# A change to a kernel

A Trainium2 kernel in raw Bass. Each change is traced through the code before it is run; then its result is given, and at the end why.

## The inputs

From the reference program:

~~~python
kernel_name = 'mk_seq_postln_d2_jaxref_r8_37ae21'
~~~

The reference program's inputs, by name, type and shape:

~~~text
L0_attn_x: float32 [4, 1024, 128]
L0_attn_t: float32 [512, 128]
L0_ffn_w_shared_in: float32 [128, 256]
L0_ffn_w_shared_out: float32 [128, 128]
L0_ffn_w1_shared: float32 [128, 256]
L0_ffn_w2: float32 [8, 128, 128]
L0_ffn_w_gate: float32 [128, 8]
L0_ffn_gate_bias: float32 [8]
L1_attn_phazor: float32 [128, 2]
L1_attn_phazor_init: float32 [128, 2]
L1_attn_last_conv_re: float32 [128]
L1_attn_last_conv_im: float32 [128]
L1_ffn_w_shared_in: float32 [128, 256]
L1_ffn_w_shared_out: float32 [128, 128]
L1_ffn_w1_shared: float32 [128, 256]
L1_ffn_w2: float32 [8, 128, 128]
L1_ffn_w_gate: float32 [128, 8]
L1_ffn_gate_bias: float32 [8]
~~~

## The kernel

This version passes the check below. Parts that the changes do not touch are left out, as marked.

~~~python
import numpy as np
import concourse.bass as bass
from concourse import mybir
from contextlib import ExitStack
F32 = mybir.dt.float32
ALU = mybir.AluOpType
ACT = mybir.ActivationFunctionType
AX = mybir.AxisListType
ADD, SUB, MUL = ALU.add, ALU.subtract, ALU.mult
P = 128
BATCH, TIME = 4, 1024
TAPS = 512
CHUNKS = TIME // P
WIDE = BATCH * P
HALF = WIDE // 2
GROUP = 512
TILES = GROUP // P
EXPERTS = 8
HALF_EXPERTS = EXPERTS // 2
EPS = 1e-5
# ... lines 21 to 23 left out
ROOT = float(np.sqrt(3.0) / 2)
ROOT_P = float(1.0 / np.sqrt(P))
GROUPS = 2 * BATCH
UNITS = 2 * GROUPS
ROUTES = 2 * BATCH
NT = 2 * TILES
LAST = UNITS - 1
PARTS = 2
PART_AT = [0, TILES - 1, TILES]
LOGITS = NT * EXPERTS
STRIP = 32
# ... lines 35 to 38 left out
def forward_matrices():
    m = np.zeros((BLOCKS, 4, P, P))
    n2, k2 = np.arange(P)[:, None], np.arange(P)[None, :]
    q_scale = {1: -1, 2: -ROOT, 3: -1, 4: -ROOT, 5: -1}
    for k1 in range(1, 6):
        angle = -2 * np.pi * (k1 + 12 * k2) * n2 / FFT
        c, s, q = np.cos(angle), np.sin(angle), q_scale[k1]
        m[k1] = c, -q * s, s, q * c
    j = np.arange(64)[None, :]
    at0, at6 = -2 * np.pi * 12 * j * n2 / FFT, -2 * np.pi * (6 + 12 * j) * n2 / FFT
    c0, s0, c6, s6 = np.cos(at0), np.sin(at0), np.cos(at6), np.sin(at6)
    s0[:, 0] = np.cos(np.pi * n2[:, 0])
    m[0] = np.hstack([c0, s0]), np.hstack([s0, c0]), np.hstack([c6, s6]), np.hstack([s6, c6])
    return m.astype(np.float32)
def inverse_matrices():
    m = np.zeros((BLOCKS, 4, P, P))
    n2, k2 = np.arange(P)[None, :], np.arange(P)[:, None]
    s_scale = {1: 1, 2: ROOT, 3: -1, 4: ROOT, 5: 1}
    for k1 in range(1, 6):
        angle = 2 * np.pi * (k1 + 12 * k2) * n2 / FFT
        c, s, q = np.cos(angle) * 2 / FFT, np.sin(angle) * 2 / FFT, s_scale[k1]
        m[k1] = c, -s, -s * q, -c * q
    j = np.arange(64)[:, None]
    at0, at6 = 2 * np.pi * 12 * j * n2 / FFT, 2 * np.pi * (6 + 12 * j) * n2 / FFT
    c0, s0, c6, s6 = (f(at) * 2 / FFT for at in (at0, at6) for f in (np.cos, np.sin))
    m[0] = np.vstack([c0, -c0]), np.vstack([-s0, -s0]), np.vstack([c6, -c6]), np.vstack([-s6, -s6])
    m[0, 0, 0] /= 2
    m[0, 0, 64] = np.cos(np.pi * n2[0]) / FFT
    return m.astype(np.float32)
LOADED = 14
FWD_PARTS = [(0, 4), (4, 8), (8, LOADED)]
FWD_SLOT = {3: (0, 1, 1, 14), 1: (2, 3, 3, 15), 5: (4, 5, 5, 16), 2: (6, 17, 7, 18), 4: (8, 19, 9, 20), 0: (10, 11, 12, 13)}
INV_SLOT = {3: (0, 1, 14, 0), 1: (2, 3, 3, 15), 5: (4, 5, 5, 16), 2: (6, 7, 17, 18), 4: (8, 9, 19, 20), 0: (10, 11, 12, 13)}
def loaded(matrices, slots):
    m = np.zeros((P, LOADED, P), np.float32)
# ... lines 74 to 78 left out
def constants():
    return {
        "fwd": loaded(forward_matrices(), FWD_SLOT),
        "inv": loaded(inverse_matrices(), INV_SLOT),
        "ident": np.eye(P, dtype=np.float32),
        "rank": np.tile(np.arange(EXPERTS, 0, -1, dtype=np.float32), (P, 1, 1)),
# ... lines 85 to 97 left out
X_PARTS = [(0, 4), (4, 7), (7, 8)]
# ... lines 99 to 102 left out
SUMMED = [2, 4]
# ... lines 104 to 112 left out
BANKS = [5, 3]
# ... lines 114 to 119 left out
def channel_turns():
    order = [(1, 0), (1, 1), (1, 2), (1, 3)]
    for n in range(UNITS):
        for k in NEXT_TURN.get(n, ()):
            order.append((1, k))
        if 0 <= n - 2 < GROUPS:
            order.append((2, n - 2))
        if 0 <= n - 4 < GROUPS:
# ... lines 128 to 132 left out
def build(nc, d, out):
    ctx = ExitStack()
    with ctx:
        def sb(name, shape, dt=F32):
            return ctx.enter_context(nc.sbuf_tensor(name, shape, dt))
        def sem(name):
            return ctx.enter_context(nc.semaphore(name))
# ... lines 140 to 144 left out
        def home(n, first=0, count=TILES):
            return y_at(n % GROUPS // 2, n % 2 * TILES + first, count)
# ... lines 147 to 151 left out
        def tile_at(half, at, other=None):
            area = (first, second)[half][:, 0:10240].rearrange("p (i c) -> p i c", c=HALF)
            return area[:, at] if other is None else area[:, at:other + 1:other - at]
        flat = [blocks(a[:, 0:10240], 40, HALF) for a in (first, second)]
        u = [[[f[2 * k + i] for i in range(2)] for k in range(BLOCKS)] for f in flat]
        FWD_AT = {name: 12 + i for i, name in enumerate((
# ... lines 158 to 172 left out
        h_shared = blocks(first[:, 9216:10240], 2, GROUP)
        drive = [blocks(second[:, i * 1024:1024 + i * 1024], 2, GROUP) for i in range(2)]
# ... lines 175 to 178 left out
        hs = (blocks(third[:, 0:3072], 6, GROUP) + blocks(third[:, 6144:8704], 5, GROUP) + blocks(hs_more[:], 2, GROUP)
# ... lines 180 to 182 left out
        UNITY = {1.0: ident[:], -1.0: filt[:, 0], 0.5: filt[:, 1], -0.5: filt[:, 2]}
        w_sin = [sb(f"w_sin{l}", [P, 2 * P]) for l in range(2)]
        w_rin = [sb(f"w_rin{l}", [P, 2 * P]) for l in range(2)]
        w_out = [sb(f"w_out{l}", [P, 1 + EXPERTS, P]) for l in range(2)]
# ... lines 187 to 190 left out
        xT = [sb(f"xT{k}", [P, GROUP]) for k in range(GROUPS)]
# ... lines 192 to 196 left out
        ssq, ve, rs = ([sb(f"{n}{i}", [P, TILES]) for i in range(2)] for n in ("ssq", "ve", "rs"))
# ... lines 198 to 202 left out
        eps = sb("eps", [P, NT])
        half_neg, half_pos = sb("half_neg", [P, NT]), sb("half_pos", [P, 1])
# ... lines 205 to 211 left out
        factor = [xT[GROUPS - 2][:], xT[GROUPS - 1][:]]
        def table_tmp(j):
            return xT[4][:, 0:1 << j], xT[5][:, 0:1 << j]
        ps = [ctx.enter_context(nc.psum_tensor(f"ps{i}", [P, GROUP], F32)) for i in range(8)]
# ... lines 216 to 218 left out
        idle_rows = xT[GROUPS - 1][:, 0:HALF]
        last_y = [ps[4], ps[5]]
# ... lines 221 to 228 left out
        gates = nc.dram_tensor("gates", (ROUTES, 2 * EXPERTS * TILES, P), F32).ap()
        x_loaded = [[sem(f"x_loaded{h}_{n}") for n in range(len(X_PARTS))] for h in range(2)]
        t_loaded, param_loaded = sem("t_loaded"), sem("param_loaded")
        fwd_loaded = [sem(f"fwd_loaded{i}") for i in range(3)]
        fwd_made, inv_made = sem("fwd_made"), sem("inv_made")
        inv_loaded, const_loaded = sem("inv_loaded"), sem("const_loaded")
        weights_loaded = [sem(f"weights_loaded{l}") for l in range(2)]
        set_up, padded, rows_set = sem("set_up"), sem("padded"), sem("rows_set")
        tab_sums, factored = sem("tab_sums"), sem("factored")
        dve_t, fwd_step = sem("dve_t"), [sem(f"fwd_step{h}") for h in range(2)]
        unity_made, sums_done, sums_kept = sem("unity_made"), sem("sums_done"), sem("sums_kept")
        t_block, x_block, t_kept = sem("t_block"), sem("x_block"), sem("t_kept")
        products, spectra, z_block, z_kept = sem("products"), sem("spectra"), sem("z_block"), sem("z_kept")
        dve_inv, pool_inv = [sem(f"dve_inv{h}") for h in range(2)], sem("pool_inv")
        inv_scaled = sem("inv_scaled")
        pool_col, pool_tab, act_tab = sem("pool_col"), sem("pool_tab"), sem("act_tab")
        dve_ln1, pool_ln1 = sem("dve_ln1"), sem("pool_ln1")
        normed1 = [sem(f"normed1_{k}") for k in range(GROUPS)]
        mean_found, centred = sem("mean_found"), sem("centred")
        ch_ready, ch_copied = sem("ch_ready"), sem("ch_copied")
        logits_done, logits_kept, logits_turned = sem("logits_done"), sem("logits_kept"), sem("logits_turned")
        dve_gate, exp_done = sem("dve_gate"), sem("exp_done")
        gate_turned, gate_copied = sem("gate_turned"), sem("gate_copied")
        gate_written = [sem(f"gate_written{i}") for i in range(2)]
        spread_done = [[sem(f"spread_done{i}_{part}") for part in range(2)] for i in range(2)]
# ... lines 254 to 259 stand in the diff
        stored = sem("stored")
        out_dram = out.rearrange("b (g n p) c -> p b g n c", p=P, g=2)
        def load_x(engine, half, part):
            lo, hi = X_PARTS[part]
            target = xy[:, half, lo:hi].rearrange("p n c -> p (n c)")
            if part == 2:
                target = tile_at(half, FWD_AT["x3"])
            source = d["L0_attn_x"][:, half, lo:hi].rearrange("p n c -> p (n c)")
            engine.dma_start(target, source).then_inc(x_loaded[half][part], 16)
        def load_fwd(engine, part):
            lo, hi = FWD_PARTS[part]
            engine.dma_start(fwd[:, lo:hi], d["fwd"][:, lo:hi]).then_inc(fwd_loaded[part], 16)
        T_KEPT = 2 * (BLOCKS - 1) + 1
        def spectra_after(half, i):
            return 2 * ((BLOCKS - 1) * half + i + 1)
        def x_turn(n):
            return CH_TURN[(1, n) if n < GROUPS else (3, n - GROUPS)] + 1
        SMALL_STEPS = 2 + 4 * (DOUBLINGS - 1) + 6 * SMALL_TABLES
        TABLES = DOUBLINGS - SMALL_TABLES
        block = ctx.enter_context(nc.Block())
        @block.sync
        def _(sp):
            sp.dma_start(t_in, d["L0_attn_t"]).then_inc(t_loaded, 16)
            load_fwd(sp, 0)
            for part in range(len(X_PARTS)):
# ... lines 285 to 292 left out
            for l in range(2):
# ... lines 294 to 296 left out
                sp.dma_start(w_out[l][:, 0], d[name + "w_shared_out"]).then_inc(weights_loaded[l], 16)
                sp.dma_start(w_out[l][:, 1:], d[name + "w2"].rearrange("e h c -> h e c")).then_inc(weights_loaded[l], 16)
# ... lines 299 to 303 left out
            def write_gates(r):
                sp.wait_ge(gate_copied, r + 1)
                batches = ROUTES_OF[r]
                target = gates[batches[0]:batches[-1] + 1].rearrange("r a c -> (r a) c")
                sp.dma_start(target, gateT[r % 2][0:len(batches) * NT * EXPERTS]).then_inc(gate_written[r % 2], 16)
            def spread_part(n, r, g, part):
                first_row = (2 * g + part) * HALF_EXPERTS * TILES
                rows = gates[r, first_row:first_row + HALF_EXPERTS * TILES].rearrange("a c -> (a c)")
                target = wbc[n % 2][:, part * HALF_EXPERTS:(part + 1) * HALF_EXPERTS]
                sp.dma_start(target.rearrange("p e c -> p (e c)"), rows.partition_broadcast(P)).then_inc(
# ... lines 314 to 324 left out
            def store(n):
                sp.wait_ge(normed, n + 1)
                b, g = (n - GROUPS) // 2, n % 2
                sp.dma_start(out_dram[:, b, g], home(n)).then_inc(stored, 16)
# ... lines 329 to 332 left out
            for n in range(UNITS):
# ... lines 334 to 339 left out
                if n - 1 >= GROUPS:
                    store(n - 1)
            sp.wait_ge(normed, LAST + 1)
            sp.dma_start(out_dram[:, BATCH - 1, 1, 0:PART_AT[1]], home(LAST, 0, PART_AT[1])).then_inc(stored, 16)
            sp.wait_ge(stored, 16 * (GROUPS - 1 + PARTS))
        @block.tensor
        def _(pe):
            mm = nc.tensor.matmul
            def filter_block(i):
# ... lines 349 to 352 left out
                for o in range(2):
                    for q in range(2):
                        if k == 0:
                            last_ = mm(t_ps[i % 2][:, (2 * o + q) * P:(2 * o + q + 1) * P], fwd[:, FWD_SLOT[0][2 * q + o], :],
                                       t_u[:, 0, q, :], start=True, stop=True)
                        else:
                            last_ = mm(t_ps[i % 2][:, o * P:(o + 1) * P], fwd[:, FWD_SLOT[k][2 * o + q], :], t_u[:, k, q, :],
                                       start=(q == 0), stop=(q == 1))
                last_.then_inc(t_block, 1)
# ... lines 362 to 372 left out
            def transform_block(half, kind, i, between=None):
                k, turn = ORDER[i], TURNS[half].index((kind, i))
                bank_free(half, turn)
                if kind == "f":
# ... lines 377 to 380 left out
                    matrices, slots, source, done = fwd, FWD_SLOT[k], u[half][k], x_block
                else:
# ... lines 383 to 386 left out
                    matrices, slots, source, done = inv, INV_SLOT[k], spec[half][k], z_block
                for o in range(2):
                    target = banks[half][turn % BANKS[half]][:, o * HALF:(o + 1) * HALF]
                    if k == 0 and kind == "f":
                        last_ = mm(target, matrices[:, slots[2 * o], :], source[o], start=True, stop=True)
                        continue
                    for q in range(2):
                        rows = prod[i % 2][q][:, o * HALF:(o + 1) * HALF] if k == 0 else source[q]
                        last_ = mm(target, matrices[:, slots[2 * o + q], :], rows, start=(q == 0), stop=(q == 1))
                    if o == 0 and between:
                        between()
                last_.then_inc(done, 1)
            def add_rows(k, between=None):
                for o, terms in enumerate(ROW_SUMS[k]):
                    for n, (name, factor_) in enumerate(terms):
                        rows = xy[:, 1, X_ORDER.index(7)] if name == "x7" else tile_at(1, FWD_AT[name])
                        last_ = mm(ps[SUMMED.index(k)][:, o * HALF:(o + 1) * HALF], UNITY[factor_], rows,
# ... lines 404 to 406 left out
                last_.then_inc(sums_done, 1)
            def channels(norm, k):
# ... lines 409 to 411 left out
                elif norm == 2:
                    pe.wait_ge(normed, k + 1)
                else:
                    pe.wait_ge(normed3, k + 1)
                if turn:
                    pe.wait_ge(ch_copied, turn)
                for t in range(TILES):
                    last_ = nc.tensor.transpose(to_ch[:, t * P:(t + 1) * P], home(k, t, 1).rearrange("p t c -> p (t c)"), ident[:])
                last_.then_inc(ch_ready, 1)
            def tokens3(m):
                pe.wait_ge(subbed, m + 1)
                if m:
                    pe.wait_ge(normed3, m)
                for t in range(TILES):
                    last_ = nc.tensor.transpose(to_tok3[:, t * P:(t + 1) * P], zT[m % 2][:, t * P:(t + 1) * P], ident[:])
                last_.then_inc(z_ready, 1)
            def logits(r):
# ... lines 429 to 434 left out
                for j in range(STRIPS):
                    x = xT[2 * (r % BATCH) + j // 2]
                    last_ = mm(r_strips[STRIP * j:STRIP * (j + 1)], w_gate[l][:],
                               x[:, j % 2 * STRIP_TOKENS:(j % 2 + 1) * STRIP_TOKENS], start=True, stop=True)
                last_.then_inc(logits_done, 1)
            def turn_logits(r):
                pe.wait_ge(logits_kept, r + 1)
                for h in range(2):
                    last_ = nc.tensor.transpose(r_turned[r][:, h * P:(h + 1) * P], logit_rows[:, h * P:(h + 1) * P], ident[:])
                last_.then_inc(logits_turned, 1)
# ... lines 445 to 449 left out
            def shared_gate(n):
                l, x = n // GROUPS, xT[n % GROUPS]
# ... lines 452 to 456 left out
                mm(gate_ps[:], w_sin[l][:, 0:P], x[:], start=True, stop=True).then_inc(gate_done, 1)
            def shared_up(n):
                l, x = n // GROUPS, xT[n % GROUPS]
                if n:
                    pe.wait_ge(h_done, 2 * n - 1)
                else:
                    pe.wait_ge(sums_kept, len(SUMMED))
                mm(shared_ps[:], w_sin[l][:, P:2 * P], x[:], start=True, stop=True).then_inc(up_done, 1)
            def hidden_shared(n):
                shared_gate(n)
                shared_up(n)
            def routed_gate(n):
                l, x = n // GROUPS, xT[n % GROUPS]
                pe.wait_ge(silu_done, 2 * n + 1)
                mm(gate_ps[:], w_rin[l][:, 0:P], x[:], start=True, stop=True).then_inc(gate_done, 1)
            def routed_up(n):
                l, x = n // GROUPS, xT[n % GROUPS]
                if n == 0:
                    pe.wait_ge(dve_gate, 4)
                if n == 1:
                    pe.wait_ge(z_kept, 24)
                if n == 2:
                    pe.wait_ge(scaled, EXPERTS)
                if n >= 3:
                    pe.wait_ge(scaled, EXPERTS * n)
                mm(routed_ps(n)[:], w_rin[l][:, P:2 * P], x[:], start=True, stop=True).then_inc(up_done, 1)
# ... lines 483 to 495 stand in the diff
                l = n // GROUPS
                pe.wait_ge(centred, (l + 1) * (1 + EXPERTS))
                if n == 0:
                    pe.wait_ge(z_kept, 24)
                if n >= 2:
                    pe.wait_ge(normed, n - 1)
                if n == 1:
                    pe.wait_ge(z_kept, 24)
                pe.wait_ge(h_done, 2 * n + 1)
                for t in range(TILES):
                    last_ = tile_rows(y_ps[n % 2], n, t)
                    if t == TILES - 1:
                        last_.then_inc(y_ready, 1)
                    for act_between in between.get(t, ()):
                        act_between()
            def last_experts():
                pe.wait_ge(normed, LAST - 1)
# ... lines 513 to 520 stand in the diff
                if 2 <= n + 1 < UNITS:
                    shared_gate(n + 1)
                    if n - 1 in NEXT_TURN:
                        turn_gates(ROUTE_SLOT[n - 2])
                    shared_up(n + 1)
                if n in NEXT_TURN:
                    batch = ROUTES_OF[ROUTE_SLOT[n - 1]][0]
                    channels(1, NEXT_TURN[n][0])
                    hidden_routed(n + 1)
                    channels(1, NEXT_TURN[n][1])
                    between[0].append(lambda: logits(batch))
                    between[0].append(lambda: channels(2, n - 2))
                    between[0].append(lambda: turn_logits(batch))
                else:
                    if 0 <= n - 2 < GROUPS:
                        channels(2, n - 2)
                    if n - 1 in ROUTE_SLOT:
                        turn_logits(ROUTES_OF[ROUTE_SLOT[n - 1]][0])
                    if 2 <= n + 1 < UNITS:
                        hidden_routed(n + 1)
                if 0 <= n - 3 < GROUPS:
                    between[1].append(lambda: tokens3(n - 3))
                if 0 <= n - 4 < GROUPS:
                    between[1].append(lambda: channels(3, n - 4))
                if n - 1 in ROUTE_SLOT and n not in NEXT_TURN:
# ... lines 546 to 551 left out
                if n == LAST:
# ... lines 553 to 555 left out
            def keep_running(count):
                for _ in range(count):
                    mm(to_ch[:, 0:HALF], idle_rows[:, 0:P], idle_rows, start=True, stop=True)
# ... lines 559 to 613 left out
        def _(act):
            run = nc.scalar.activation
            act.dma_start(params[:], d["params"]).then_inc(param_loaded, 16)
            def keep_filter(i):
                k = ORDER[i]
                act.wait_ge(t_block, i + 1)
                if k == 0:
                    run(t_spec[:, 0:4], t_ps[i % 2][:].rearrange("p (a c) -> p a c", a=4), ACT.Copy).then_inc(t_kept, 1)
                    return
                at = 3 * k + 1
                run(t_spec[:, at:at + 2], t_ps[i % 2][:, 0:2 * P].rearrange("p (a c) -> p a c", a=2), ACT.Copy).then_inc(t_kept, 1)
                run(t_spec[:, at + 2], t_ps[i % 2][:, 0:P], ACT.Copy).then_inc(t_kept, 1)
            def make_forward(part):
                act.wait_ge(fwd_loaded[part], 16)
                if part == 0:
                    run(fwd[:, 14:16], fwd[:, 0:3:2], ACT.Copy, scale=-1.0).then_inc(fwd_made, 1)
                if part == 1:
                    run(fwd[:, 16], fwd[:, 4], ACT.Copy, scale=-1.0).then_inc(fwd_made, 1)
                    run(fwd[:, 17], fwd[:, 7], ACT.Copy, scale=ROOT).then_inc(fwd_made, 1)
                    run(fwd[:, 18], fwd[:, 6], ACT.Copy, scale=-ROOT).then_inc(fwd_made, 1)
                if part == 2:
                    run(fwd[:, 19], fwd[:, 9], ACT.Copy, scale=ROOT).then_inc(fwd_made, 1)
                    run(fwd[:, 20], fwd[:, 8], ACT.Copy, scale=-ROOT).then_inc(fwd_made, 1)
            def make_inverse():
                act.wait_ge(inv_loaded, 16)
                run(inv[:, 14], inv[:, 1], ACT.Copy, scale=-1.0).then_inc(inv_made, 1)
                run(inv[:, 15:17], inv[:, 2:5:2], ACT.Copy, scale=-1.0).then_inc(inv_made, 1)
                run(inv[:, 17:20:2], inv[:, 7:10:2], ACT.Copy, scale=ROOT).then_inc(inv_made, 1)
                run(inv[:, 18:21:2], inv[:, 6:9:2], ACT.Copy, scale=-ROOT).then_inc(inv_made, 1)
            def keep_inverse(half, i):
                bank = banks[half][TURNS[half].index(("i", i)) % BANKS[half]]
                act.wait_ge(z_block, 6 * half + i + 1)
                for o in range(2):
                    run(u[half][ORDER[i]][o], bank[:, o * HALF:(o + 1) * HALF], ACT.Copy).then_inc(z_kept, 1)
            def scale_differences():
                act.wait_ge(dve_inv[1], after(INV, "rm"))
                rows = tile_at(1, INV_AT["rm"], INV_AT["sm"])
                run(rows, rows, ACT.Copy, scale=ROOT).then_inc(inv_scaled, 1)
            def halve_sums():
                act.wait_ge(dve_inv[1], after(INV, "m"))
                run(tile_at(1, INV_AT["ph"], INV_AT["mh"]), tile_at(1, INV_AT["p"], INV_AT["m"]), ACT.Copy, scale=0.5).then_inc(
                    inv_scaled, 1)
            def keep_sums(k):
                n = SUMMED.index(k)
                act.wait_ge(sums_done, n + 1)
                run(tile_at(1, 2 * k, 2 * k + 1), ps[n][:].rearrange("p (i c) -> p i c", i=2), ACT.Copy).then_inc(sums_kept, 1)
            def centre_weights(l):
                act.wait_ge(weights_loaded[l], 16 * (5 + STRIPS))
                for e in range(1 + EXPERTS):
                    run(junk[e], w_out[l][:, e], ACT.Copy, scale=-1.0 / P, accum_out=w_mean[l][:, e:e + 1]).then_inc(mean_found, 1)
                for e in range(1 + EXPERTS):
                    act.wait_ge(mean_found, l * (1 + EXPERTS) + e + 1)
                    run(w_out[l][:, e], w_out[l][:, e], ACT.Identity, bias=w_mean[l][:, e:e + 1]).then_inc(centred, 1)
            def normalise1(k):
                b, g = k // 2, k % 2
                act.wait_ge(pool_ln1, (ln1_piece(k) + 1) * 2)
                for t in range(TILES):
                    chunk = g * TILES + t
                    last_ = run(y_chunk(b, chunk), y_chunk(b, chunk), ACT.Identity,
                                bias=sh1[:, b, chunk:chunk + 1], scale=rs1[:, b, chunk:chunk + 1])
                last_.then_inc(normed1[k], 1)
            def copy_channels(norm, k):
                turn = CH_TURN[(norm, k)]
                act.wait_ge(ch_ready, turn + 1)
                if norm == 2:
                    if k >= 4:
                        act.wait_ge(driven, 2 * (k - 3))
                    target = x2T[k % 4]
                else:
                    if norm == 1 and k == 4:
                        act.wait_ge(tab_sums, 2 * TABLES)
                    if norm == 1 and k == GROUPS - 2:
                        act.wait_ge(factored, 4)
                    target = xT[k][:]
                run(target, to_ch[:], ACT.Copy).then_inc(ch_copied, 1)
# ... lines 689 to 700 left out
                act.wait_ge(dve_gate, gate_steps(r) + 2 * count)
                run(expo[:, 0:count * NT], shifted[:, 0:count * NT], ACT.Exp).then_inc(exp_done, 1)
            def copy_gates(r):
                act.wait_ge(gate_turned, r + 1)
                if r >= 2:
                    act.wait_ge(gate_written[r % 2], 16 * (r // 2))
                rows = len(ROUTES_OF[r]) * NT * EXPERTS
                run(gateT[r % 2][0:rows], r_gateT[0:rows], ACT.Copy).then_inc(gate_copied, 1)
            def tile(n, t):
                return home(n, t, 1).rearrange("p t c -> p (t c)")
            def squares(n):
                act.wait_ge(summed, n + 1)
                if n >= 2:
                    act.wait_ge(pool_ve, n - 1)
                for t in range(TILES):
                    last_ = run(tile(n, t), y_ps[n % 2][:, t * P:(t + 1) * P], ACT.Square, scale=ROOT_P,
                                accum_out=ssq[n % 2][:, t:t + 1])
                last_.then_inc(squared, 1)
            def normalise(n):
                act.wait_ge(pool_rs, n + 1)
                for t in range(TILES):
                    last_ = run(tile(n, t), y_ps[n % 2][:, t * P:(t + 1) * P], ACT.Copy, scale=rs[n % 2][:, t:t + 1])
                last_.then_inc(normed, 1)
            def last_squares(part):
                act.wait_ge(summed, LAST + part + 1)
# ... lines 726 to 739 stand in the diff
                    act.wait_ge(pool_rs3, 2 * (m - 1))
                for t in range(TILES):
                    run(tile(m, t), to_tok3[:, t * P:(t + 1) * P], ACT.Copy, scale=-1.0 / P,
                        accum_out=nm3[m % 2][:, t:t + 1]).then_inc(meant3, 1)
                for t in range(TILES):
                    act.wait_ge(meant3, m * TILES + t + 1)
                    last_ = run(tile(m, t), to_tok3[:, t * P:(t + 1) * P], ACT.Square, bias=nm3[m % 2][:, t:t + 1],
                                accum_out=ssq3[m % 2][:, t:t + 1])
                last_.then_inc(squared3, 1)
            def normalise3(m):
                act.wait_ge(pool_rs3, 2 * (m + 1))
                for t in range(TILES):
                    last_ = run(tile(m, t), to_tok3[:, t * P:(t + 1) * P], ACT.Identity,
                                bias=sh3[m % 2][:, t:t + 1], scale=rs3[m % 2][:, t:t + 1])
                last_.then_inc(normed3, 1)
            def table_products(j):
                n, re, im, tmp = 1 << j, powers[:, j, 0:1], powers[:, j, 1:2], table_tmp(j)
                act.wait_ge(pool_tab, SMALL_STEPS)
                if j > SMALL_TABLES:
                    act.wait_ge(tab_sums, 2 * (j - SMALL_TABLES))
                run(cosT[:, n:2 * n], cosT[:, 0:n], ACT.Copy, scale=re).then_inc(act_tab, 1)
                run(tmp[0], sinT[:, 0:n], ACT.Copy, scale=im).then_inc(act_tab, 1)
                run(sinT[:, n:2 * n], sinT[:, 0:n], ACT.Copy, scale=re).then_inc(act_tab, 1)
                run(tmp[1], cosT[:, 0:n], ACT.Copy, scale=im).then_inc(act_tab, 1)
            def factor_products(half):
                at = slice(half * GROUP, (half + 1) * GROUP)
# ... lines 766 to 771 left out
                run(in_re[:, at], cosT[:, at], ACT.Copy, scale=phazor_init[:, 0:1]).then_inc(act_tab, 1)
                run(factor[0], sinT[:, at], ACT.Copy, scale=phazor_init[:, 1:2]).then_inc(act_tab, 1)
                run(in_im[:, at], cosT[:, at], ACT.Copy, scale=phazor_init[:, 1:2]).then_inc(act_tab, 1)
                run(factor[1], sinT[:, at], ACT.Copy, scale=phazor_init[:, 0:1]).then_inc(act_tab, 1)
            def slot(n):
# ... lines 777 to 782 left out
                else:
# ... lines 784 to 789 left out
                    if 0 <= n - 2 < GROUPS:
# ... lines 791 to 797 left out
                if 0 <= n - 4 < GROUPS:
# ... lines 799 to 803 left out
                if 0 <= n - 4 < GROUPS:
# ... lines 805 to 819 left out
                if 0 <= n - 3 < GROUPS:
# ... lines 821 to 832 left out
            for scale in (-1.0, 0.5, -0.5):
                run(UNITY[scale], ident[:], ACT.Copy, scale=scale).then_inc(unity_made, 1)
# ... lines 835 to 844 left out
            copy_channels(1, 1)
            normalise1(3)
            copy_channels(1, 2)
            keep_logits(0)
            copy_channels(1, 3)
            keep_logits(1)
            exponentials(0)
            keep_inverse(1, 0)
            silu(0, 0)
            keep_inverse(1, 1)
            silu(0, 1)
            table_products(3)
            copy_gates(0)
            keep_inverse(1, 2)
            table_products(4)
            keep_inverse(1, 3)
            scale_differences()
            table_products(5)
            keep_inverse(1, 4)
            table_products(6)
            keep_inverse(1, 5)
            silu(1, 0)
            halve_sums()
            silu(1, 1)
            table_products(7)
# ... lines 870 to 880 stand in the diff
            tt, ts_ = nc.gpsimd.tensor_tensor, nc.gpsimd.tensor_scalar
            for l in range(2):
                nc.gpsimd.memset(w_gate[l][:], 0.0).then_inc(padded, 1)
                nc.gpsimd.memset(bias[l][:], 0.0).then_inc(padded, 1)
            nc.gpsimd.memset(half_neg[:], -0.5).then_inc(set_up, 1)
            nc.gpsimd.memset(eps[:], EPS).then_inc(set_up, 1)
            nc.gpsimd.memset(half_pos[:], 0.5).then_inc(set_up, 1)
            nc.gpsimd.memset(euler[:], float(np.e)).then_inc(set_up, 1)
            nc.gpsimd.memset(cosT[:, 0:1], 1.0).then_inc(pool_tab, 1)
            nc.gpsimd.memset(sinT[:, 0:1], 0.0).then_inc(pool_tab, 1)
            zr, zi = powers[:, :, 0], powers[:, :, 1]
            def decay():
                pool.wait_ge(param_loaded, 16)
                pool.wait_ge(set_up, 4)
                tt(col[:, 0:2], phazor, phazor, MUL).then_inc(pool_col, 1)
                pool.wait_ge(pool_col, 1)
                tt(col[:, 2:3], col[:, 0:1], col[:, 1:2], ADD).then_inc(pool_col, 1)
                pool.wait_ge(pool_col, 2)
                tt(col[:, 3:4], col[:, 2:3], half_pos[:, 0:1], ALU.pow).then_inc(pool_col, 1)
                tt(col[:, 4:5], col[:, 2:3], half_neg[:, 0:1], ALU.pow).then_inc(pool_col, 1)
                pool.wait_ge(pool_col, 4)
                ts_(powers[:, 0, 0:2], phazor, col[:, 4:5], None, MUL).then_inc(pool_col, 1)
                ts_(col[:, 5:6], col[:, 3:4], -1.0, None, MUL).then_inc(pool_col, 1)
                pool.wait_ge(pool_col, 6)
                tt(col[:, 6:7], euler[:, 0:1], col[:, 5:6], ALU.pow).then_inc(pool_col, 1)
                pool.wait_ge(pool_col, 7)
            def square_power(j):
# ... lines 908 to 911 left out
                ts_(powers[:, j + 1, 1:2], re, im, 2.0, MUL, MUL).then_inc(pool_tab, 1)
                pool.wait_ge(pool_tab, 2 + 4 * j + 3)
                tt(zr[:, j + 1:j + 2], powers[:, j, 2:3], powers[:, j, 3:4], SUB).then_inc(pool_tab, 1)
            def small_table(j):
# ... lines 916 to 921 left out
                ts_(cosT[:, n:2 * n], cosT[:, 0:n], re, None, MUL).then_inc(pool_tab, 1)
                ts_(tmp[0], sinT[:, 0:n], im, None, MUL).then_inc(pool_tab, 1)
                ts_(sinT[:, n:2 * n], cosT[:, 0:n], im, None, MUL).then_inc(pool_tab, 1)
                ts_(tmp[1], sinT[:, 0:n], re, None, MUL).then_inc(pool_tab, 1)
# ... lines 926 to 933 left out
            def factor_sums(half):
                at = slice(half * GROUP, (half + 1) * GROUP)
# ... lines 936 to 953 left out
            def inverse_sums(part):
# ... lines 955 to 958 left out
                def y(n, other=None):
                    return xy[:, 1, n] if other is None else xy[:, 1, n:other + 1:other - n]
# ... lines 961 to 972 left out
                    own("f")
                    tt(at("s", "w"), at("rm", "sm"), at("uu", "f"), ADD).then_inc(pool_inv, 1)
                    tt(at("qr"), at("q"), at("r"), ADD).then_inc(pool_inv, 1)
                    tt(at("qm", "gv"), at("q", "g"), at("r", "v"), SUB).then_inc(pool_inv, 1)
                    own("qm")
                    tt(y(1, 2), at("qr", "w"), at("s", "gv"), ADD).then_inc(pool_inv, 1)
                if part == 4:
                    tt(y(4, 6), at("w", "ep"), at("gv", "aR"), SUB).then_inc(pool_inv, 1)
                    tt(y(5), at("qr"), at("s"), SUB).then_inc(pool_inv, 1)
                    tt(y(7), at("qm"), at("um"), ADD).then_inc(pool_inv, 1)
            def scale_shift1(piece):
                b, first_, count = LN1_PIECES[piece]
                at = slice(first_, first_ + count)
                pool.wait_ge(dve_ln1, ln1_steps(piece + 1))
                tt(rs1[:, b, at], ve1[:, b, at], half_neg[:, 0:count], ALU.pow).then_inc(pool_ln1, 1)
                pool.wait_ge(pool_ln1, piece * 2 + 1)
                tt(sh1[:, b, at], nm1[:, b, at], rs1[:, b, at], MUL).then_inc(pool_ln1, 1)
            def root(n):
                pool.wait_ge(squared, n + 1)
                tt(ve[n % 2][:], ssq[n % 2][:], eps[:, 0:TILES], ADD).then_inc(pool_ve, 1)
                pool.wait_ge(pool_ve, n + 1)
                if n >= 2:
                    pool.wait_ge(normed, n - 1)
                tt(rs[n % 2][:], ve[n % 2][:], half_neg[:, 0:TILES], ALU.pow).then_inc(pool_rs, 1)
# ... lines 997 to 1007 stand in the diff
                pool.wait_ge(pool_ve3, m + 1)
                if m >= 2:
                    pool.wait_ge(normed3, m - 1)
                tt(rs3[m % 2][:], ve3[m % 2][:], half_neg[:, 0:TILES], ALU.pow).then_inc(pool_rs3, 1)
                pool.wait_ge(pool_rs3, 2 * m + 1)
                tt(sh3[m % 2][:], nm3[m % 2][:], rs3[m % 2][:], MUL).then_inc(pool_rs3, 1)
            def drive_state(m):
                lo, hi = m % 2 * GROUP, (m % 2 + 1) * GROUP
                pool.wait_ge(ch_copied, CH_TURN[(2, m)] + 1)
                if m >= 2:
                    pool.wait_ge(subbed, m - 1)
                else:
                    pool.wait_ge(factored, 2 * (m + 1))
                tt(drive[0][m % 2], x2T[m % 4], in_re[:, lo:hi], MUL).then_inc(driven, 1)
                tt(drive[1][m % 2], x2T[m % 4], in_im[:, lo:hi], MUL).then_inc(driven, 1)
            def turn_state(m):
                lo, hi = m % 2 * GROUP, (m % 2 + 1) * GROUP
                pool.wait_ge(scanned, 2 * m + 2)
                tt(drive[0][m % 2], state[0][:, lo:hi], cosT[:, lo:hi], MUL).then_inc(turned, 1)
                tt(drive[1][m % 2], state[1][:, lo:hi], sinT[:, lo:hi], MUL).then_inc(turned, 1)
                pool.wait_ge(turned, 2 * m + 2)
                if m >= 2:
                    pool.wait_ge(z_ready, m - 1)
                tt(zT[m % 2], drive[0][m % 2], drive[1][m % 2], SUB).then_inc(subbed, 1)
            def slot(n):
# ... lines 1033 to 1045 left out
                if 0 <= n - 2 < GROUPS:
                    drive_state(n - 2)
                if 0 <= n - 3 < GROUPS:
                    root3(n - 3)
                if 0 <= n - 2 < GROUPS:
# ... lines 1051 to 1079 left out
            for part in range(PARTS):
                last_root(part)
        @block.vector
        def _(dve):
            tt, ts_, stt = nc.vector.tensor_tensor, nc.vector.tensor_scalar, nc.vector.scalar_tensor_tensor
            def filter_sums(piece):
# ... lines 1086 to 1089 left out
                if piece == 0:
                    dve.wait_ge(t_loaded, 16)
                    ts_(t0[0:1, :], t0[0:1, :], 1.0, None, ADD).then_inc(dve_t, 1)
# ... lines 1093 to 1174 left out
            def inverse_transform(half, part):
# ... lines 1176 to 1182 left out
                def y(n, other=None):
                    return xy[:, half, n] if other is None else xy[:, half, n:other + 1:other - n]
# ... lines 1185 to 1221 left out
            def moments1(piece):
                b, first_, count = LN1_PIECES[piece]
                at, here = slice(first_, first_ + count), slice(b * NT + first_, b * NT + first_ + count)
# ... lines 1225 to 1238 left out
                ts_(nm1[:, b, at], sums[:, :, 0], -0.5, None, MUL).then_inc(dve_ln1, 1)
                dve.wait_ge(dve_ln1, done + 2)
                stt(qm1[:, b, at], dm1[:, b, at], 0.25, dm1[:, b, at], MUL, MUL).then_inc(dve_ln1, 1)
                ts_(se1[:, b, at], sums[:, :, 1], 1.0 / P, EPS, MUL, ADD).then_inc(dve_ln1, 1)
                dve.wait_ge(dve_ln1, done + 5)
                tt(ve1[:, b, at], se1[:, b, at], qm1[:, b, at], ADD).then_inc(dve_ln1, 1)
            def best(target, source):
                nc.vector.tensor_reduce(target, source, AX.X, ALU.max).then_inc(dve_gate, 1)
            def route_first(r):
# ... lines 1248 to 1262 left out
                for i, b in enumerate(batches):
                    at = slice(i * NT, (i + 1) * NT)
# ... lines 1265 to 1309 left out
                   over_experts(all_(rtotal)).rearrange("p (g t) e -> p g t e", t=TILES), MUL).then_inc(dve_gate, 1)
            def hidden(n, kind):
                dve.wait_ge(up_done, 2 * n + kind + 1)
                dve.wait_ge(silu_done, 2 * n + kind + 1)
                if kind == 0:
                    target, up = h_shared[n % 2], shared_ps[:]
                else:
                    target = up = routed_ps(n)[:]
                tt(target, up, sil[kind], MUL).then_inc(h_done, 1)
            def scale_rows(n, between):
                dve.wait_ge(h_done, 2 * n + 2)
                rows = routed_ps(n)
                if n == 1:
                    dve.wait_ge(spectra, spectra_after(1, BLOCKS - 2))
                    dve.wait_ge(z_kept, 24)
                for e in range(EXPERTS):
                    if e % HALF_EXPERTS == 0:
                        dve.wait_ge(spread_done[n % 2][e // HALF_EXPERTS], 16 * (n // 2 + 1))
                    tt(hs[(EXPERTS * n + e) % 16], rows[:], wbc[n % 2][:, e], MUL).then_inc(scaled, 1)
                    if e in between:
                        between[e]()
            def tiles(ap):
                return ap.rearrange("p (t c) -> p t c", c=P)
            def add_input(n):
                dve.wait_ge(y_ready, n + 1)
# ... lines 1335 to 1343 stand in the diff
            def scan(m):
                lo, hi = m % 2 * GROUP, (m % 2 + 1) * GROUP
                dve.wait_ge(pool_col, 13)
                for part in range(2):
                    dve.wait_ge(driven, 2 * m + part + 1)
                    if m >= 2:
                        dve.wait_ge(turned, 2 * m - 3 + part)
                    if m % 2:
                        dve.wait_ge(scanned, 2 * m - 1 + part)
                    start = state[part][:, lo - 1:lo] if m % 2 else col[:, 10 + part:11 + part]
                    nc.vector.tensor_tensor_scan(state[part][:, lo:hi], col[:, 6:7].to_broadcast([P, GROUP]),
                                                 drive[part][m % 2], start, MUL, ADD).then_inc(scanned, 1)
            def slot(n):
                if n:
                    add_input(n - 1)
                between = {}
                if 2 <= n + 1 < UNITS:
                    hidden(n + 1, 0)
                if n in NEXT_TURN:
                    moments1(ln1_piece(TURN_SLOT[n + 1][0]))
                    hidden(n + 1, 1)
                    route_first(ROUTE_SLOT[n - 1])
                    between[2] = lambda: route_second(ROUTE_SLOT[n - 1])
                else:
                    if n - 1 in ROUTE_SLOT:
# ... lines 1369 to 1375 left out
                if 0 <= n - 3 < GROUPS:
# ... lines 1377 to 1379 left out
                if 0 <= n - 2 < GROUPS:
# ... lines 1381 to 1390 left out
                multiply_spectra(0, i)
            forward_transform(1, 0)
            forward_transform(1, 1)
            for part in range(4):
                inverse_transform(0, part)
            moments1(0)
            inverse_transform(0, 4)
            moments1(1)
            moments1(2)
            multiply_spectra(1, 0)
            multiply_spectra(1, 1)
            multiply_spectra(1, 2)
            multiply_spectra(1, 3)
            forward_transform(1, 2)
            multiply_spectra(1, 4)
            route_first(0)
            route_second(0)
            multiply_spectra(1, 5)
            hidden(0, 0)
            hidden(0, 1)
            inverse_transform(1, 0)
            inverse_transform(1, 1)
            scale_rows(0, {})
            hidden(1, 0)
            hidden(1, 1)
# ... lines 1416 to 1423 stand in the diff
PARAMS = ["L1_attn_phazor", "L1_attn_phazor_init", "L1_attn_last_conv_re", "L1_attn_last_conv_im"]
def laid_out(name, value):
    if name == "L0_attn_x":
        x = value.reshape(2, 2, CHUNKS, P, P).transpose(3, 0, 2, 1, 4)[:, :, X_ORDER]
        return x.reshape(P, 2, CHUNKS, HALF)
    if name == "L0_attn_t":
        return value.reshape(TAPS // P, P, P)[T_ORDER].transpose(1, 0, 2)
    return value
def kernel(**inputs):
    import concourse.bacc as bacc
    from concourse.bass_utils import run_bass_kernel_spmd
    nc = bacc.Bacc("TRN2", target_bir_lowering=False, num_devices=1)
    arrays, aps = {}, {}
    params = np.hstack([inputs[n].reshape(P, -1) for n in PARAMS])
    for name, value in [(n, inputs[n]) for n in INPUTS] + [("params", params)] + list(constants().items()):
        a = np.ascontiguousarray(laid_out(name, value))
        arrays[f"in_{name}"] = a
        aps[name] = nc.dram_tensor(f"in_{name}", a.shape, mybir.dt.from_np(a.dtype), kind="ExternalInput").ap()
    out = nc.dram_tensor("out_0", (BATCH, TIME, P), F32, kind="ExternalOutput").ap()
    build(nc, aps, out)
    r = run_bass_kernel_spmd(nc, [arrays], core_ids=[0])
    return r.results[0]["out_0"]
~~~

## The check

Each version is built for the chip and then run in the instruction-level simulator with its race detector on. The run must end, and the outputs must be finite and agree with the reference within bounds. A version can fail by a data race, a semaphore race, a deadlock, NaN or inf, wrong values, a read of memory that it has not written, or a refusal by the build. The simulator fills memory that was never written with NaN and refuses most reads of bytes that still belong to an earlier tile.

## Change 1, to the kernel above

~~~diff
--- before.py
+++ after.py
@@ -254,6 +254,7 @@
         gate_done, up_done, silu_done, h_done = (sem(n) for n in ("gate_done", "up_done", "silu_done", "h_done"))
         scaled, y_ready, summed = sem("scaled"), sem("y_ready"), sem("summed")
         squared, pool_ve, pool_rs, normed = sem("squared"), sem("pool_ve"), sem("pool_rs"), sem("normed")
+        eps_set, last_normed = sem("eps_set"), sem("last_normed")
         driven, scanned, turned, subbed = sem("driven"), sem("scanned"), sem("turned"), sem("subbed")
         z_ready, z_added = sem("z_ready"), sem("z_added")
         meant3, squared3, pool_ve3, pool_rs3, normed3 = sem("meant3"), sem("squared3"), sem("pool_ve3"), sem("pool_rs3"), sem("normed3")
@@ -483,13 +484,14 @@
             def hidden_routed(n):
                 routed_gate(n)
                 routed_up(n)
-            def tile_rows(target, n, t):
+            def tile_rows(target, n, t, place=None):
                 l, at = n // GROUPS, slice(t * P, (t + 1) * P)
-                mm(target[:, at], h_shared[n % 2][:, at], w_out[l][:, 0], start=True, stop=False)
+                place = at if place is None else place
+                mm(target[:, place], h_shared[n % 2][:, at], w_out[l][:, 0], start=True, stop=False)
                 for e in range(EXPERTS):
                     if t == 0:
                         pe.wait_ge(scaled, EXPERTS * n + e + 1)
-                    last_ = mm(target[:, at], hs[(EXPERTS * n + e) % 16][:, at], w_out[l][:, 1 + e], start=False,
+                    last_ = mm(target[:, place], hs[(EXPERTS * n + e) % 16][:, at], w_out[l][:, 1 + e], start=False,
                                stop=(e == EXPERTS - 1))
                 return last_
             def experts(n, between):
@@ -513,8 +515,10 @@
                 pe.wait_ge(normed3, GROUPS)
                 pe.wait_ge(h_done, 2 * LAST + 1)
                 for part in range(PARTS):
+                    if part:
+                        pe.wait_ge(eps_set, 1)
                     for t in range(PART_AT[part], PART_AT[part + 1]):
-                        last_ = tile_rows(last_y[part], LAST, t)
+                        last_ = tile_rows(last_y[part], LAST, t, slice((t - PART_AT[part]) * P, (t - PART_AT[part] + 1) * P))
                     last_.then_inc(y_ready, 1)
             def slot(n):
                 between = {t: [] for t in range(TILES)}
@@ -726,14 +730,18 @@
                 if part == 0:
                     act.wait_ge(pool_ve, LAST - 1)
                 for t in range(PART_AT[part], PART_AT[part + 1]):
-                    last_ = run(tile(LAST, t), last_y[part][:, t * P:(t + 1) * P], ACT.Square, scale=ROOT_P,
-                                accum_out=ssq[LAST % 2][:, t:t + 1])
+                    if part == 0:
+                        target, source = tile(LAST, t), last_y[0][:, t * P:(t + 1) * P]
+                    else:
+                        target, source = drive[0][0][:, 0:P + 1], last_y[1][:, 0:P + 1]
+                    last_ = run(target, source, ACT.Square, scale=ROOT_P, accum_out=ssq[LAST % 2][:, t:t + 1])
                 last_.then_inc(squared, 1)
-            def last_normalise(part):
-                act.wait_ge(pool_rs, LAST + part + 1)
-                for t in range(PART_AT[part], PART_AT[part + 1]):
-                    last_ = run(tile(LAST, t), last_y[part][:, t * P:(t + 1) * P], ACT.Copy, scale=rs[LAST % 2][:, t:t + 1])
-                last_.then_inc(normed, 1)
+            def last_normalise(tiles_):
+                act.wait_ge(pool_rs, LAST + 1)
+                for t in tiles_:
+                    last_ = run(tile(LAST, t), last_y[0][:, t * P:(t + 1) * P], ACT.Copy, scale=rs[LAST % 2][:, t:t + 1])
+                if tiles_[-1] == PART_AT[1] - 1:
+                    last_.then_inc(normed, 1)
             def squares3(m):
                 act.wait_ge(z_added, m + 1)
                 if m >= 2:
@@ -870,11 +878,11 @@
             table_products(8)
             for n in range(UNITS):
                 slot(n)
-            for part in range(PARTS):
-                last_squares(part)
-            for part in range(PARTS):
-                last_normalise(part)
-            act.wait_ge(normed, LAST + PARTS)
+            last_squares(0)
+            last_normalise((0, 1))
+            last_squares(1)
+            last_normalise((2,))
+            act.wait_ge(last_normed, 1)
             act.dma_start(out_dram[:, BATCH - 1, 1, PART_AT[1]:TILES], home(LAST, PART_AT[1], TILES - PART_AT[1])).then_inc(stored, 16)
         @block.gpsimd
         def _(pool):
@@ -997,11 +1005,13 @@
             def last_root(part):
                 at = slice(PART_AT[part], PART_AT[part + 1])
                 pool.wait_ge(squared, LAST + part + 1)
-                tt(ve[LAST % 2][:, at], ssq[LAST % 2][:, at], eps[:, at], ADD).then_inc(pool_ve, 1)
-                pool.wait_ge(pool_ve, LAST + part + 1)
+                source = ssq[LAST % 2]
                 if part == 0:
+                    source = ve[LAST % 2]
+                    tt(source[:, at], ssq[LAST % 2][:, at], eps[:, at], ADD).then_inc(pool_ve, 1)
+                    pool.wait_ge(pool_ve, LAST + 1)
                     pool.wait_ge(normed, LAST - 1)
-                tt(rs[LAST % 2][:, at], ve[LAST % 2][:, at], half_neg[:, at], ALU.pow).then_inc(pool_rs, 1)
+                tt(rs[LAST % 2][:, at], source[:, at], half_neg[:, at], ALU.pow).then_inc(pool_rs, 1)
             def root3(m):
                 pool.wait_ge(squared3, m + 1)
                 ts_(ve3[m % 2][:], ssq3[m % 2][:], 1.0 / P, EPS, MUL, ADD).then_inc(pool_ve3, 1)
@@ -1335,9 +1345,14 @@
                 tt(tiles(y_ps[n % 2][:]), tiles(y_ps[n % 2][:]), home(n), ADD).then_inc(summed, 1)
             def last_input(part):
                 lo, hi = PART_AT[part], PART_AT[part + 1]
-                y = tiles(last_y[part][:])[:, lo:hi]
+                y = tiles(last_y[part][:])[:, lo - PART_AT[part]:hi - PART_AT[part]]
                 dve.wait_ge(y_ready, LAST + part + 1)
                 tt(y, y, home(LAST, lo, hi - lo), ADD).then_inc(summed, 1)
+            def last_tile():
+                t = PART_AT[1]
+                dve.wait_ge(pool_rs, LAST + PARTS)
+                ts_(home(LAST, t, 1).rearrange("p t c -> p (t c)"), last_y[1][:, 0:P], rs[LAST % 2][:, t:t + 1], None,
+                    MUL).then_inc(last_normed, 1)
             def add_tokens(m):
                 dve.wait_ge(z_ready, m + 1)
                 tt(tiles(to_tok3[:]), tiles(to_tok3[:]), home(m), ADD).then_inc(z_added, 1)
@@ -1416,8 +1431,11 @@
             scale_rows(1, {})
             for n in range(UNITS):
                 slot(n)
+            dve.wait_ge(normed3, GROUPS)
+            nc.vector.memset(last_y[1][:, P:P + 1], float(np.sqrt(P * EPS))).then_inc(eps_set, 1)
             for part in range(PARTS):
                 last_input(part)
+            last_tile()
 INPUTS = ["L0_attn_x", "L0_attn_t", "L0_ffn_w_shared_in", "L0_ffn_w_shared_out", "L0_ffn_w1_shared", "L0_ffn_w2",
           "L0_ffn_w_gate", "L0_ffn_gate_bias", "L1_ffn_w_shared_in", "L1_ffn_w_shared_out", "L1_ffn_w1_shared", "L1_ffn_w2",
           "L1_ffn_w_gate", "L1_ffn_gate_bias"]
~~~

### Trace

**Step 1. Hunks in order.**
1. Two new semaphores, `eps_set` and `last_normed`.
2. `tile_rows` gains `place`, the output columns; the operand columns stay `at`.
3. `last_experts` waits `eps_set` before part 1 and packs each part from column 0 of `last_y[part]` (`ps[4]`, `ps[5]`).
4. `last_squares(1)` reads 129 columns of `ps[5]`, writes junk to `drive[0][0][:, 0:129]`, and accumulates into `ssq[1][:, 3:4]`.
5. `last_normalise` takes a tile list, reads only `last_y[0]`, and increments `normed` once.
6. The ACT tail is reordered; the last DMA waits `last_normed`.
7. `last_root(1)` drops the eps add and raises `ssq` to -0.5 directly.
8. `last_input` uses packed columns; the new `last_tile` on DVE scales tile 3.
9. The DVE tail adds a wait on `normed3` and a memset of `ps[5]` column 128.

**Step 2. Columns.** `PART_AT = [0, 3, 4]`. Part 0 has t = 0, 1, 2 and places 0:128, 128:256, 256:384, as before. Part 1 has t = 3: the place is 0:128, while `h_shared` and `hs` are read at 384:512. `last_input(1)` takes `[:, 0:1]` of the tiled bank and `home(LAST, 3, 1)`, both one tile. For ordinary units `place` is None and becomes `at`. The indices agree. The t == 0 waits on `scaled` up to 128 occur in part 0 and still precede part 1 on PE.

**Step 3. Does column 128 hold the right value?** The memset writes sqrt(128 · 1e-5) ≈ 0.03578. Square with scale 1/sqrt(128) gives 1e-5, so the accumulator holds mean square plus EPS, which is what the removed add produced. Might the matmul group's `start=True` erase the column? The Trainium skill's PSUM page says that such a matmul clears has_written bits over the bank and not data, and that bytes it does not write keep their values. The nine matmuls and `last_input(1)` touch only 0:128. The value is an fp32 write by VectorE into PSUM, which is legal.

**Step 4. Memset against earlier and later users of `ps[5]`.** Later: the memset increments `eps_set`, and PE waits for 1 before its first part 1 matmul; PE is then ordered behind it. ACT and DVE reads follow through `y_ready` 17 and `summed` 17.
Earlier: DVE waits `normed3` 8, while PE waits both `normed` 14 and `normed3` 8. Is the missing `normed` 14 a hole? If `ps[5]` were `y_ps[1]`, `normalise(13)` could still be reading it: `add_input(14)` needs `y_ready` 15, and `experts(14)` needs only `normed` 13. If `ps[5]` is `to_tok3`, `normed3` 8 covers its last reader. The naming lines are left out. Two banks and two waits suggest that one bank is `y_ps[1]` and the other `to_tok3`, in the order of `last_y`. The wait chosen for the memset fits `ps[5]` as `to_tok3`. No printed line contradicts this, but none proves it.

**Step 5. Does the eps wait deadlock?** DVE reaches the memset after `slot(15)`, whose `add_input(14)` needs `y_ready` 15 from `experts(14)`. Nothing printed before the memset needs part 0 or part 1 of the last unit. `normed3` 8 comes from `normalise3(7)`, which ACT does in its slots. PE part 0 does not wait on `eps_set`. No cycle is seen.

**Step 6. Scratch `drive[0][0]`.** It is 512 wide, so 129 columns fit. The last users are m = 6: Pool writes, DVE scan reads, and the Pool subtraction reading it. `squares3(7)` on ACT waited `z_added` 8, whose DVE add waited `z_ready` 8, whose PE transposes waited `subbed` 8. That chain covers m = 6, including the scans, since `turn_state` waited `scanned`. ACT writes it much later. `drive` coexists with the live buffers of the middle units, so an overlap with `home` or `hs` would already spoil those units. Nothing reads the junk.

**Step 7. `ssq`, `ve`, `rs`.** Column 3 of `ssq[1]`: its old reader `root(13)` is covered by ACT's `pool_ve` 14 in part 0, earlier on the same queue. Pool waits `squared` 17 before reading it. The removed wait `pool_ve` 17 guarded only the removed `ve` write. `rs[1][:, 3:4]` against `normalise(13)`: Pool waited `normed` 14 in part 0. `pool_ve` now ends at 16, and no printed wait asks for 17. `pool_rs` still goes 15, 16, 17.

**Step 8. ACT tail.** Order: squares 0, normalise tiles 0 and 1 after `pool_rs` 16, squares 1 after `summed` 17, normalise tile 2. Does SP store before tiles 0 and 1 are written? Their list ends at 1, and 1 ≠ 2, so it increments nothing; tile 2's instruction lifts `normed` to 16. ACT is strict FIFO per the Trainium skill's PSUM page, and the increment sits on the latest of the three, as in `normalise`. SP waits 16 and stores tiles 0 to 2. The old wait for 17 is gone with its producer.

**Step 9. `last_tile`.** DVE waits `pool_rs` 17, which follows `squared` 17 and so `summed` 17: the PSUM sum, the read of `home(LAST, 3)` and the scalar have landed. Shapes are [P, 128], with one PSUM input and one [P, 1] SBUF scalar, legal for VectorE. The output increments `last_normed`; ACT waits 1 and stores that tile. `stored` totals 16 · (7 + 2) = 144, the value that SP waits for.

**Step 10. Bank conflicts.** While PE writes `ps[5]` in part 1, DVE and ACT work on `ps[4]`. While ACT normalises tile 2 from `ps[4]`, DVE `last_tile` reads `ps[5]`. ACT's read of `ps[5]` ends before `squared` 17, hence before `last_tile`. Each bank has one engine at a time.

**Step 11. Weighing.** No printed line yields a fault. The riskiest new access is the memset of `ps[5]` column 128: `eps_set` closes its later side, and `dve.wait_ge(normed3, GROUPS)` closes its earlier side provided that the bank is `to_tok3`. Failing that, a data race would be met first. The forecast is that the version passes.

Verdict before the run: it passes the check (chance of passing: 84 in 100).

### Result

The version passed the check.

## Why change 1 passed

A near version failed with a data race:

~~~text
PsumBankConflict: PSUM bank conflict (core 0): PE WRITE(ps5) and the earlier DVE WRITE(ps5) both use PSUM bank 5, partitions 0-31, and nothing orders them: the earlier instruction is DVE instruction #470 and engine PE is only synchronized with DVE instructions through #468.
Prior Instruction I-3603 : DVE Memset wait:S[normed3]>=8 out=[dt.float32@ps5_set+128:[[512, 128], [1, 1]]] mode=Const constant=1024625407  update:S[eps_set]++1
[cut]
~~~

From that version to this one:

~~~diff
--- before.py
+++ after.py
@@ -516,4 +516,6 @@
                 pe.wait_ge(h_done, 2 * LAST + 1)
                 for part in range(PARTS):
+                    if part:
+                        pe.wait_ge(eps_set, 1)
                     for t in range(PART_AT[part], PART_AT[part + 1]):
                         last_ = tile_rows(last_y[part], LAST, t, slice((t - PART_AT[part]) * P, (t - PART_AT[part] + 1) * P))
@@ -728,6 +730,4 @@
                 if part == 0:
                     act.wait_ge(pool_ve, LAST - 1)
-                else:
-                    act.wait_ge(eps_set, 1)
                 for t in range(PART_AT[part], PART_AT[part + 1]):
                     if part == 0:
~~~

The weakest place is the new `nc.vector.memset(last_y[1][:, P:P + 1], ...)`. DVE issues it into `ps[5]`, the bank where PE then writes tile 3, and the columns being disjoint (128 against 0:128) does not help. The rule comes from the Trainium skill's PSUM page and the message: engines must be ordered per bank and quadrant, not per address.

`pe.wait_ge(eps_set, 1)`, placed before the part 1 matmuls, supplies that order. The near version put `act.wait_ge(eps_set, 1)` in `last_squares` instead, which ordered ACT but not PE. Its message names the pair: the DVE Memset, waiting `normed3` >= 8 and writing `ps5_set+128`, and a PE write of ps5. PE was synchronized only through DVE instruction #468, and the memset is #470.

Dropping the ACT wait costs nothing. Part 1 runs `eps_set` 1, `y_ready` 17, `summed` 17, so ACT's 129-column read is already behind the memset.

The value also survives. By the PSUM page, `start=True` clears has_written bits and not data, and no matmul writes column 128. Square with `ROOT_P` then adds 0.00128 / 128 = 1e-5, replacing the dropped EPS add.

On the earlier side, `dve.wait_ge(normed3, GROUPS)` is likely enough because `ps[5]` is `to_tok3`, though that naming is left out.

On a chip. No chip run of this version is shown, and a pass in the simulator leaves that open.

The trace in hindsight. The forecast was right. Step 4 decided it on the later side of the memset: PE is "ordered behind it" through `eps_set`, exactly the line that the near version lacked.

The recounts hold: `scaled` 128, `squared`, `summed` and `pool_rs` 17, `pool_ve` and `normed` 16, `stored` 16 · 9 = 144.

Step 4 guessed that `ps[5]` is `to_tok3`. The pass settles that the simulator finds no unordered access before the memset, but does not print the name. Step 5 rested on left-out ACT slot lines for `normalise3(7)`, and the pass settles that there is no deadlock. Step 6 argued the absence of overlap for `drive[0][0]` partly from the middle units; the pass shows no harm there.

To carry over. When a kernel seeds a spare column of a PSUM bank from VectorE, check that the engine next writing that bank waits for the seed, even on disjoint columns; a wait on the engine that later reads it does not order the writer.
